# A change to a kernel

A Trainium2 kernel in raw Bass. Each change is traced through the code before it is run; then its result is given, and at the end why.

## The inputs

From the reference program:

~~~python
kernel_name = 'mk_adaln_d2_jaxref_r8_e32f8c'
~~~

The reference program's inputs, by name, type and shape:

~~~text
L0_attn_x: float32 [16, 256, 128]
L0_attn_Wq: float32 [128, 128]
L0_attn_bq: float32 [128]
L0_attn_gq: float32 [128]
L0_attn_betaq: float32 [128]
L0_attn_Wk: float32 [128, 128]
L0_attn_bk: float32 [128]
L0_attn_gk: float32 [128]
L0_attn_betak: float32 [128]
L0_attn_Wv: float32 [128, 128]
L0_attn_bv: float32 [128]
L0_attn_gv: float32 [128]
L0_attn_betav: float32 [128]
L0_attn_Wfq: float32 [128, 128]
L0_attn_bfq: float32 [128]
L0_attn_Wfk: float32 [128, 128]
L0_attn_bfk: float32 [128]
L0_attn_ga: float32 [128]
L0_attn_ba: float32 [128]
L0_attn_W1: float32 [128, 512]
L0_attn_b1: float32 [512]
L0_attn_W2: float32 [512, 128]
L0_attn_b2: float32 [128]
L0_ffn_Wqkv: float32 [6, 128, 3072]
L0_ffn_q_scale: float32 [6, 64]
L0_ffn_k_scale: float32 [6, 64]
L0_ffn_Wo: float32 [6, 1024, 128]
L0_ffn_ln_g: float32 [6, 128]
L0_ffn_ln_b: float32 [6, 128]
L0_ffn_W1: float32 [6, 128, 682]
L0_ffn_b1: float32 [6, 682]
L0_ffn_W2: float32 [6, 341, 128]
L0_ffn_b2: float32 [6, 128]
L0_c: float32 [16, 128]
L0_wmod: float32 [128, 768]
L1_attn_Wq: float32 [128, 1024]
L1_attn_Wkv: float32 [128, 128]
L1_attn_Wout: float32 [1024, 128]
L1_attn_bout: float32 [128]
L1_attn_rel_emb: float32 [32, 16]
L1_ffn_w1: float32 [128, 512]
L1_ffn_b1: float32 [512]
L1_ffn_w2: float32 [512, 128]
L1_ffn_b2: float32 [128]
L1_c: float32 [16, 128]
L1_wmod: float32 [128, 768]
~~~

## The kernel

This version passes the check below. Parts that the changes do not touch are left out, as marked.

~~~python
import concourse.bass as bass
from concourse import mybir
from contextlib import ExitStack
F32 = mybir.dt.float32
BF16 = mybir.dt.bfloat16
F32R = mybir.dt.float32r
ALU = mybir.AluOpType
ACT = mybir.ActivationFunctionType
AX = mybir.AxisListType
D = 128
NB = 16
SEQ = 256
TOK = NB * SEQ
GRP = 512
NGRP = TOK // GRP
SPG = GRP // SEQ
TPG = GRP // D
HEADS = 16
HD = 64
INNER = HEADS * HD
# ... lines 21 to 27 left out
WIN = 32
KEYS = 2 * WIN
# ... lines 30 to 34 left out
def three_passes(nc, out, lhs, rhs, start=True, stop=True):
    nc.tensor.matmul(out, lhs[0], rhs[0], start=start, stop=False)
    nc.tensor.matmul(out, lhs[0], rhs[1], start=False, stop=False)
    return nc.tensor.matmul(out, lhs[1], rhs[0], start=False, stop=stop)
# ... lines 39 to 48 left out
def window_attention(nc, layer, g, w):
    yT, ident, identb, maskb = g.yT, g.ident, g.identb, g.maskb
    HG = HEADS // 2
    PR = HG // 2
    UPS = 4
    UPL = UPS * NB
    WPT = 128 // WIN
    VW = HD + 1
    VDMA = [16 * 8, 16 * 8, 16 * 10, 16 * 10]
    with ExitStack() as ctx:
        sb = lambda n, s, d=F32: ctx.enter_context(nc.sbuf_tensor("wa_" + n, s, d))
        ps = lambda n, *s: ctx.enter_context(nc.psum_tensor("wa_" + n, [128, *s, 512], F32))
# ... lines 61 to 68 left out
        xp = [sb(f"x{n}", [128, SEQ], F32R) for n in ("high", "low")]
# ... lines 70 to 78 left out
        qT = sb("qT", [128, 2, PR, 128])
        kT = sb("kT", [128, 2, PR, WIN + SEQ])
        vt = sb("vt", [128, UPS, 2, PR, VW])
        vv = sb("vv", [128, UPS, WPT, PR, VW])
        pb = sb("pb", [128, 2, PR, 2, KEYS])
        pT = sb("pT", [128, 2, PR, 128])
        nm = sb("nm", [128, 2, 2, PR])
        rs = sb("rs", [128, 2, PR])
        on = sb("on", [128, 2, PR, 2, HD])
        oT = sb("oT", [128, 2, HEADS // 2, 128])
        PJ = [ps("pj0"), ps("pj1")]
        TA, TB = ps("ta"), ps("tb")
        SC, OB = ps("sc", 2), ps("ob", 2)
# ... lines 92 to 94 left out
            def was(self, lag):
                return UPS * self.lead + self.k >= lag
            def has(self, lag):
                return self.was(lag) and (not self.tail or self.k < lag)
            def count(self, per, lag, r):
                here = layer * (UPL * per) + (per * (UPS * self.lead + self.k - lag) + r)
                return here if self.loop is None else here + self.loop * (UPS * per)
# ... lines 102 to 113 left out
            def par(self, lag):
                return (self.k - lag) % 2
            def ring(self, lag):
                return (self.k - lag) % UPS
# ... lines 118 to 448 left out
        self.par = at % 2
    def count(self, per, r, lag=0):
        n = self.base + (per * (self.at - lag) + r)
        return n if self.loop is None else n + self.loop * (per * self.step)
    def has(self, lag):
        return self.loop is not None and self.at >= 1 or self.at >= lag
# ... lines 455 to 457 left out
    def cols(self, start=0, size=GRP):
        if self.loop is None:
            return slice(self.at * GRP + start, self.at * GRP + start + size)
        return bass.ds(self.loop * (GRP * self.step) + (self.at * GRP + start), size)
    def seq(self, q):
        if self.loop is None:
            return slice(self.at * SPG + q, self.at * SPG + q + 1)
        return bass.ds(self.loop * (SPG * self.step) + (self.at * SPG + q), 1)
# ... lines 466 to 470 left out
        for name, lag in order:
# ... lines 472 to 480 left out
def ring_wait(eng, sem, grp, per, lag=2):
# ... lines 482 to 484 left out
def layernorm_modulate(nc, tag, g, dst, scale, bias, from_dram=None):
    with ExitStack() as ctx:
        sb = lambda n, s, d=F32: ctx.enter_context(nc.sbuf_tensor(tag + n, s, d))
        ps = lambda n: ctx.enter_context(nc.psum_tensor(tag + n, [128, GRP], F32))
        sem = phase_semaphores(nc, ctx, tag)
        src = sb("src", [128, 2, TPG, D])
# ... lines 491 to 495 left out
        TA = [ps("ta0"), ps("ta1")]
# ... lines 497 to 501 left out
        with nc.Block() as block:
            if from_dram is not None:
                @block.sync
                def _(sp):
                    tokens = from_dram.rearrange("b (t p) f -> p (b t) f", p=128)
                    def front(u):
                        ring_wait(sp, normed, u, 1)
                        ring_wait(sp, turned, u, 1)
                        t = slice(u.at * TPG, (u.at + 1) * TPG) if u.loop is None else bass.ds(
                            u.loop * (2 * TPG) + u.at * TPG, TPG)
                        sp.dma_start(src[:, u.par], tokens[:, t, :]).then_inc(src_ready[u.par], 16)
                    skewed(sp, LN_ORDER, {"front": front})
# ... lines 514 to 558 left out
            def _(pool):
                def front(u):
                    pool.wait_ge(aggr, u.count(1, 1))
                    nc.gpsimd.tensor_tensor(rstd[:, u.par, :], mv[:, u.par, :, 1], g.eps[:, 0:TPG], ALU.add).then_inc(varp, 1)
                    pool.wait_ge(varp, u.count(1, 1))
                    nc.gpsimd.tensor_tensor(rstd[:, u.par, :], rstd[:, u.par, :], g.mhalf[:, 0:TPG],
                                            ALU.pow).then_inc(rstd_done, 1)
                skewed(pool, LN_ORDER, {"stats": front})
            @block.scalar
            def _(act):
# ... lines 569 to 576 left out
                def back(u):
                    act.wait_ge(back_done, u.count(1, 1))
                    for q in range(SPG):
                        nc.scalar.activation(dst[:, u.cols(q * SEQ, SEQ)], TB[u.par][:, q * SEQ:(q + 1) * SEQ],
                                             ACT.Identity, bias=bias[:, u.seq(q)],
                                             scale=scale[:, u.seq(q)]).then_inc(out_done, 1)
# ... lines 583 to 585 left out
    sb = lambda n, s, d=F32: ctx.enter_context(nc.sbuf_tensor("lw_" + n, s, d))
# ... lines 587 to 596 left out
    xs, loaded = g.lw.xs, g.wa_sems.xs_ready
# ... lines 598 to 600 left out
    fs, loaded = g.lw.fs, g.gm_sems.fs_ready
# ... lines 602 to 611 left out
    lw, loaded = g.lw, g.wa_sems.gated_loaded
# ... lines 613 to 623 left out
def first_attention_weights(nc, g, w):
    with ExitStack() as ctx:
        sem = phase_semaphores(nc, ctx, "fw_")
        loaded, high, pads = sem("loaded"), sem("high"), sem("pads")
        with nc.Block() as block:
            @block.sync
            def _(sp):
                attention_weights_load(sp, 0, g, w, loaded)
                sp.wait_ge(pads, 1)
                shifted_sequence_load(sp, g, 0)
            @block.vector
            def _(dve):
                nc.vector.memset(g.lw.xs[:, 0:1], 0.0)
                nc.vector.memset(g.lw.fs[:, :], 0.0).then_inc(pads, 1)
                full, (hi, lo) = g.lw.wqkv_full, g.lw.wqkv
                dve.wait_ge(loaded, 48)
                nc.vector.tensor_copy(hi[:, :, :], full[:, :, :]).then_inc(high, 1)
                dve.wait_ge(high, 1)
                nc.vector.tensor_tensor(lo[:, :, :], full[:, :, :], hi[:, :, :].bitcast(F32), ALU.subtract)
GM_SEMS = ("w_next", "w_high", "xn_parts", "fs_ready", "fs_turned", "stats", "aggr", "varp", "rstd", "normed", "xn_turned",
           "xn_out", "gate_done", "a_done", "gelu_done", "act_done", "down_done", "y_out")
def gated_mlp(nc, layer, g, w):
    yT, ident = g.yT, g.ident
    with ExitStack() as ctx:
        sb = lambda n, s, d=F32: ctx.enter_context(nc.sbuf_tensor("gm_" + n, s, d))
        ps = lambda n: ctx.enter_context(nc.psum_tensor("gm_" + n, [128, GRP], F32))
# ... lines 650 to 658 left out
        xp = [sb(f"x{n}", [128, GRP], F32R) for n in ("high", "low")]
        gl = sb("gl", [128, 2, GRP])
        hid = sb("hid", [128, 2, GRP])
        TA, TB, Y = ps("ta"), ps("tb"), ps("y")
# ... lines 663 to 682 left out
        with nc.Block() as block:
            @block.sync
            def _(sp):
                attention_weights_load(sp, (layer + 1) % DEPTH, g, w, s.w_next)
                with sp.Fori(0, NGRP - 1) as loop:
                    u = L(1, loop)
                    sp.wait_ge(s.fs_turned, u.n(1, 1, 1))
                    shifted_group_load(sp, g, u)
                sp.wait_ge(s.y_out, L(0).n(1, 1))
                shifted_sequence_load(sp, g, 0)
            @block.tensor
            def _(pe):
# ... lines 695 to 736 left out
            def _(act):
                def norm(u):
# ... lines 739 to 741 left out
                    nc.scalar.activation(xnT[:, :], TB[:, :], ACT.Identity, bias=vec[:, 1:2],
                                         scale=vec[:, 0:1]).then_inc(s.xn_out, 1)
# ... lines 744 to 748 left out
                def multiply(u, turn_later, norm_next, split_next):
                    for j in range(GCH):
# ... lines 751 to 753 left out
                        nc.scalar.activation(gl[0:r, j % 2, :], GT[j % 2][0:r, :], ACT.Gelu,
                                             bias=b1[0:r, 1, j:j + 1]).then_inc(s.gelu_done, 1)
# ... lines 756 to 760 left out
            def _(dve):
                rows = TA[:, :].rearrange("p (t f) -> p t f", t=TPG)
# ... lines 763 to 807 left out
            def _(pool):
                WCOLS = 3 * INNER // (NGRP - 2)
                full, hi, lo = (x[:, :, :].rearrange("p t n -> p (t n)") for x in (g.lw.wqkv_full, *g.lw.wqkv))
                def split_weights(u):
                    here = slice((u.at - 1) * WCOLS, u.at * WCOLS) if u.loop is None else bass.ds(u.loop * WCOLS, WCOLS)
# ... lines 813 to 832 left out
def linear_attention(nc, g, w):
    yT, ident = g.yT, g.ident
    with ExitStack() as ctx:
        sb = lambda n, s, d=F32: ctx.enter_context(nc.sbuf_tensor("la_" + n, s, d))
        ps = lambda n: ctx.enter_context(nc.psum_tensor("la_" + n, [128, GRP], F32))
# ... lines 838 to 863 left out
        nm = sb("nm", [HEADS, SPG])
# ... lines 865 to 885 left out
        with nc.Block() as block:
            @block.sync
            def _(sp):
                for n, v in enumerate((w.Wq, w.Wk, w.Wv)):
                    sp.dma_start(wqkv[:, n, :], v).then_inc(s.loaded, 16)
                for n, v in enumerate((w.Wfq, w.Wfk)):
                    sp.dma_start(wf[:, n, :], v).then_inc(s.loaded, 16)
                for n, v in enumerate((w.bq, w.bk, w.bv, w.gq, w.betaq, w.gk, w.betak, w.bfq, w.bfk, w.ga, w.ba)):
                    sp.dma_start(vec[:, n:n + 1], v.unsqueeze(1)).then_inc(s.loaded, 16)
                for n, v in enumerate((w.gv, w.betav)):
                    sp.dma_start(gvb[:, n, :], v.unsqueeze(0).broadcast_to((128, D))).then_inc(s.loaded, 16)
                for dst, v in ((hmask, w.c_hmask), (hsel, w.c_hsel), (hprobe, w.c_hprobe), (hselT, w.c_hselT)):
                    sp.dma_start(dst[:, :], v).then_inc(s.loaded, 16)
            ALL_LOADED = 16 * 22
            @block.tensor
            def _(pe):
# ... lines 902 to 975 left out
            def _(act):
                act.wait_ge(s.loaded, ALL_LOADED)
                nc.scalar.activation(pk0[:, :], vec[:, 8:9], ACT.Tanh).then_inc(s.pk0_t, 1)
                def project(u):
                    ring_wait(act, s.rowed, u, 3, 1)
                    for n in range(3):
                        act.wait_ge(s.projected, u.count(3, n + 1))
                        nc.scalar.activation(col[:, n, :], A[n][:, :], ACT.Identity,
                                             bias=vec[:, n:n + 1]).then_inc(s.col_out, 1)
                def to_cols(u):
# ... lines 986 to 988 left out
                    for q in range(SPG):
                        nc.scalar.activation(qk[:, u.par, 0, q * SEQ:(q + 1) * SEQ], A[2][:, q * SEQ:(q + 1) * SEQ],
                                             ACT.Identity, bias=vec[:, 4:5], scale=vec[:, 3:4],
                                             accum_out=qsum[:, u.par, q:q + 1]).then_inc(s.qk_out, 1)
                    act.wait_ge(s.coled, u.count(2, 2))
                    nc.scalar.activation(qk[:, u.par, 1, :], A[3][:, :], ACT.Identity, bias=vec[:, 6:7],
                                         scale=vec[:, 5:6]).then_inc(s.qk_out, 1)
                def feature(u):
                    ring_wait(act, s.num_done, u, 2, 1)
                    for n in range(2):
                        act.wait_ge(s.phi_done, u.count(2, n + 1))
                        nc.scalar.activation(phi[:, n, :], B[n][:, :], ACT.Tanh,
                                             bias=vec[:, 7 + n:8 + n]).then_inc(s.tanh_done, 1)
                    act.wait_ge(s.nm_done, u.count(1, 1))
                    ring_wait(act, s.sct_turned, u, 1, 1)
                    for q in range(SPG):
                        nc.scalar.activation(ex[:, q, :], B[2][0:HEADS, q * SEQ:(q + 1) * SEQ], ACT.Exp,
                                             bias=nm[:, q:q + 1], accum_out=tot[:, q:q + 1])
                    nc.scalar.activation(z0[:, :], nm[:, :], ACT.Exp).then_inc(s.exp_done, 1)
                def finish(u):
                    act.wait_ge(s.an_turned, u.count(1, 1))
                    nc.scalar.activation(aT[:, u.cols()], B[1][:, :], ACT.Identity, bias=vec[:, 10:11],
                                         scale=vec[:, 9:10]).then_inc(s.a_out, 1)
                skewed(act, LA_ORDER, {"project": project, "to_cols": to_cols, "feature": feature, "finish": finish})
            @block.vector
            def _(dve):
# ... lines 1015 to 1049 left out
                def weigh(u):
# ... lines 1051 to 1058 left out
                    nc.vector.tensor_tensor(ex[:, :, :], ex[:, :, :], rc[:, :].unsqueeze(2).broadcast_to(
                        (HEADS, SPG, SEQ)), ALU.mult).then_inc(s.ex_done, 1)
# ... lines 1061 to 1071 left out
                def sum_(u):
# ... lines 1073 to 1075 left out
                    nc.vector.scalar_tensor_tensor(out=ks[:, :], in0=sct[:, TPG * HEADS:TPG * HEADS + SPG],
                                                   scalar=pk0[:, 0:1], in1=kv[:, :, D], op0=ALU.mult,
                                                   op1=ALU.add).then_inc(s.ks_done, 1)
# ... lines 1079 to 1084 left out
                def divide(u):
# ... lines 1086 to 1093 left out
                    nc.vector.reciprocal(dn[:, :, :], dn[:, :, :]).then_inc(s.rdn_done, 1)
                    dve.wait_ge(s.rdn_done, u.count(1, 1))
                    for q in range(SPG):
                        nc.vector.tensor_tensor(
# ... lines 1098 to 1100 left out
                            ALU.mult).then_inc(s.ao_done, 1)
# ... lines 1102 to 1110 left out
                def finish(u):
# ... lines 1112 to 1117 left out
                    nc.vector.tensor_tensor(yT[:, u.cols()], yT[:, u.cols()], aT[:, u.cols()], ALU.add).then_inc(s.y_out, 1)
# ... lines 1119 to 1121 left out
            def _(pool):
                pool.wait_ge(s.loaded, ALL_LOADED)
                pool.wait_ge(s.pads, 1)
                def to_rows(u):
                    pool.wait_ge(s.aggr, u.count(1, 1))
                    nc.gpsimd.tensor_tensor(rstd[:, :], mv[:, :, 1], g.eps[:, 0:3 * TPG], ALU.add).then_inc(s.varp, 1)
                    pool.wait_ge(s.varp, u.count(1, 1))
                    nc.gpsimd.tensor_tensor(rstd[:, :], rstd[:, :], g.mhalf[:, 0:3 * TPG], ALU.pow).then_inc(s.rstd_done, 1)
                def to_cols(u):
                    pool.wait_ge(s.normed, u.count(3, 3))
                    ring_wait(pool, s.kv_done, u, 1)
                    nc.gpsimd.tensor_tensor(vt[:, u.par, :, 0:D], row[:, 2, :, :], gvb[:, 0, :].unsqueeze(1).broadcast_to(
                        (128, TPG, D)), ALU.mult).then_inc(s.vt_scaled, 1)
                    pool.wait_ge(s.vt_scaled, u.count(1, 1))
                    nc.gpsimd.tensor_tensor(vt[:, u.par, :, 0:D], vt[:, u.par, :, 0:D], gvb[:, 1, :].unsqueeze(
                        1).broadcast_to((128, TPG, D)), ALU.add).then_inc(s.vt_ready, 1)
                def divide(u):
                    pool.wait_ge(s.aggr2, u.count(1, 1))
                    nc.gpsimd.tensor_tensor(rstd2[:, :], mv2[:, :, 1], g.eps[:, 0:TPG], ALU.add).then_inc(s.varp2, 1)
# ... lines 1141 to 1144 left out
def plain_mlp(nc, tag, g, src, w1_d, b1_d, w2_d, b2_d, gate, skip=None, out_d=None):
    xT, ident = g.xT, g.ident
    with ExitStack() as ctx:
        sb = lambda n, s, d=F32: ctx.enter_context(nc.sbuf_tensor(tag + n, s, d))
        ps = lambda n: ctx.enter_context(nc.psum_tensor(tag + n, [128, GRP], F32))
# ... lines 1150 to 1155 left out
        sm = sb("sm", [128, 2, GRP])
        xo = sb("xo", [128, 2, GRP])
        rows = sb("rows", [128, 2, TPG, D])
        H = [ps(f"h{i}") for i in range(MCH)]
        Y = [ps("y0"), ps("y1")]
        R = [ps("r0"), ps("r1")]
        loaded, up_done, gelu_done, down_done, sum_done, x_out, turned, row_out = map(sem, (
            "loaded", "up_done", "gelu_done", "down_done", "sum_done", "x_out", "turned", "row_out"))
        stored = [sem("stored0"), sem("stored1")]
        order = [("up", 0), ("down", 1)] + ([("turn", 1)] if out_d is None else [("turn", 2)])
        with nc.Block() as block:
            @block.sync
            def _(sp):
                sp.dma_start(w1[:, :], w1_d).then_inc(loaded, 16)
                for j in range(MCH):
                    sp.dma_start(b1[:, j:j + 1], b1_d[j * 128:(j + 1) * 128].unsqueeze(1)).then_inc(loaded, 16)
                sp.dma_start(w2[:, :, :], w2_d.rearrange("(j p) n -> p j n", p=128)).then_inc(loaded, 16)
                sp.dma_start(b2[:, :], b2_d.unsqueeze(1)).then_inc(loaded, 16)
                if out_d is not None:
                    tokens = out_d.rearrange("b (t p) f -> p (b t) f", p=128)
                    def turn(u):
# ... lines 1177 to 1179 left out
                        sp.dma_start(tokens[:, t, :], rows[:, u.par]).then_inc(stored[u.par], 16)
                    skewed(sp, order, {"turn": turn})
                    for sem_ in stored:
                        sp.wait_ge(sem_, 16 * (NGRP // 2))
            @block.tensor
            def _(pe):
# ... lines 1186 to 1199 left out
                def turn(u):
                    pe.wait_ge(x_out, u.count(1, 1))
# ... lines 1202 to 1211 left out
            def _(act):
                act.wait_ge(loaded, 16 * (3 + MCH))
                def up(u):
                    ring_wait(act, down_done, u, 1)
                    for j in range(MCH):
                        act.wait_ge(up_done, u.count(MCH, j + 1))
                        nc.scalar.activation(hid[:, u.par, j, :], H[j][:, :], ACT.Gelu,
                                             bias=b1[:, j:j + 1]).then_inc(gelu_done, 1)
                skewed(act, order, {"up": up})
            @block.vector
            def _(dve):
                dve.wait_ge(loaded, 16 * (3 + MCH))
                def down(u):
                    dve.wait_ge(down_done, u.count(1, 1))
                    ring_wait(dve, x_out, u, 1)
                    if skip is None:
                        nc.vector.tensor_scalar(sm[:, u.par, :], Y[u.par][:, :], b2[:, 0:1], None,
                                                ALU.add).then_inc(sum_done, 1)
                    else:
                        nc.vector.scalar_tensor_tensor(out=sm[:, u.par, :], in0=Y[u.par][:, :], scalar=b2[:, 0:1],
                                                       in1=skip[:, u.cols()], op0=ALU.add,
                                                       op1=ALU.add).then_inc(sum_done, 1)
# ... lines 1234 to 1236 left out
                    for q in range(SPG):
                        here = u.cols(q * SEQ, SEQ)
                        to = xT[:, here] if out_d is None else xo[:, u.par, q * SEQ:(q + 1) * SEQ]
                        last = nc.vector.scalar_tensor_tensor(
                            out=to, in0=sm[:, u.par, q * SEQ:(q + 1) * SEQ], scalar=gate[:, u.seq(q)],
                            in1=xT[:, here], op0=ALU.mult, op1=ALU.add)
                    last.then_inc(x_out, 1)
                def turn(u):
                    dve.wait_ge(turned, u.count(1, 1))
                    if u.at >= 2 or u.loop is not None:
                        dve.wait_ge(stored[u.par], Group(u.at - 2, u.loop, 2).turns(16))
                    nc.vector.tensor_copy(rows[:, u.par].rearrange("p t f -> p (t f)"), R[u.par][:, :]).then_inc(row_out, 1)
                steps = {"down": down}
                if out_d is not None:
                    steps["turn"] = turn
                skewed(dve, order, steps)
class PairSlot:
    UPS = HEADS // 2
    def __init__(self, k, loop=None, tail=False):
        self.k, self.loop = k, loop
        self.tail = tail
        self.lead = NB if tail else 1 if loop is not None else 0
    def has(self, lag):
        u = self.k - lag
        return u >= 0 if self.lead == 0 else u < 0 if self.tail else True
    def was(self, lag):
        return self.lead > 0 or self.k >= lag
    def count(self, per, lag, r):
        here = per * (self.UPS * self.lead + self.k - lag) + r
        return here if self.loop is None else here + self.loop * (self.UPS * per)
    def seqs(self, per, lag, r):
        here = per * (self.lead + (self.k - lag) // self.UPS) + r
        return here if self.loop is None else here + self.loop * per
    def cols(self, lag):
        first = (self.lead + (self.k - lag) // self.UPS) * SEQ
        return slice(first, first + SEQ) if self.loop is None else bass.ds(self.loop * SEQ + first, SEQ)
    def seq(self, lag):
        first = self.lead + (self.k - lag) // self.UPS
        return slice(first, first + 1) if self.loop is None else bass.ds(self.loop + first, 1)
    def pair(self, lag):
# ... lines 1277 to 1290 stand in the diff
        bout = sb("bout", [128, 1])
        emb = sb("emb", [BUCKETS, HEADS])
        hot = sb("hot", [BUCKETS, SPAN])
        ones = sb("ones", [1, HEADS])
        off = sb("off", [1, SPAN])
        swap = sb("swap", [128, 128])
        dist = sb("dist", [HEADS, SPAN])
        hank = sb("hank", [128, HEADS, SEQ])
        bias = sb("bias", [128, HEADS, SPAN])
# ... lines 1300 to 1319 stand in the diff
        def run(eng, slot):
            for k in range(8):
                slot(PairSlot(k))
# ... lines 1323 to 1329 stand in the diff
            def _(sp):
                for dst, src in ((emb[:, :], w.rel_emb), (hot[:, :], w.c_hot), (off[:, :], w.c_off), (swap[:, :], w.c_swap),
                                 (wq[:, :], w.Wq), (wkk[:, 0, :], w.Wkv[:, 0:HD]), (wkk[:, 1, :], w.Wkv[:, 0:HD]),
                                 (wv[:, 0, :], w.Wkv[:, HD:2 * HD]), (wv[:, 1, :], w.Wkv[:, HD:2 * HD]),
                                 (wout[:, :, :], w.Wout.rearrange("(j p) n -> p j n", p=128)),
                                 (bout[:, :], w.bout.unsqueeze(1)), (ones[:, :], w.c_ones)):
                    sp.dma_start(dst, src).then_inc(s.loaded, 16)
# ... lines 1337 to 1345 stand in the diff
                nc.tensor.matmul(PY[0:HEADS, 0:SPAN], emb[:, :], hot[:, :], start=True, stop=False)
                nc.tensor.matmul(PY[0:HEADS, 0:SPAN], ones[:, :], off[:, :], start=False, stop=True).then_inc(s.dist_mm, 1)
                pe.wait_ge(s.spread, 16)
                for n in range(HEADS // 2):
                    if n >= 2:
                        pe.wait_ge(s.swap_out, n - 1)
# ... lines 1352 to 1433 stand in the diff
            def _(act):
# ... lines 1435 to 1482 stand in the diff
                    nc.vector.tensor_copy(bias[:, 2 * n:2 * n + 2, 0:128], two[:, :, 128:256])
# ... lines 1484 to 1518 stand in the diff
        sb = lambda n, s, d=F32: ctx.enter_context(nc.sbuf_tensor("md_" + n, s, d))
        sem = phase_semaphores(nc, ctx, "md_")
        c = sb("c", [NB, 2, D])
        e = sb("e", [NB, 2, D])
        cT = sb("cT", [128, 2, NB])
        wm = sb("wm", [128, 2, 6 * D])
        raw = sb("raw", [128, 2, 6, NB])
        sg = sb("sg", [128, 2, 2, NB])
        pc = ctx.enter_context(nc.psum_tensor("md_pc", [128, 512], F32))
        pm = ctx.enter_context(nc.psum_tensor("md_pm", [128, 512], F32))
        names = "loaded exp_done plus inv silu turned cT_out mod_done raw_out sign mag ready consts bf".split()
        s = type("Sems", (), {n: sem(n) for n in names})
        with nc.Block() as block:
            @block.sync
            def _(sp):
                for l in range(2):
                    sp.dma_start(c[:, l, :], w.c[l]).then_inc(s.loaded, 16)
                    sp.dma_start(wm[:, l, :], w.wmod[l]).then_inc(s.loaded, 16)
                sp.dma_start(g.ident[:, :], w.c_ident).then_inc(s.loaded, 16)
                sp.dma_start(g.band[:, :, :], w.c_band.rearrange("t p k -> p t k")).then_inc(s.loaded, 16)
                sp.dma_start(g.cbase[:, :, :, :], w.c_cbase.rearrange("t p j d -> p t j d")).then_inc(s.loaded, 16)
                sp.dma_start(g.sbase[:, :, :, :], w.c_sbase.rearrange("t p j d -> p t j d")).then_inc(s.loaded, 16)
            @block.scalar
            def _(act):
                act.wait_ge(s.loaded, 128)
                nc.scalar.activation(e[:, :, :], c[:, :, :], ACT.Exp, scale=-1.0).then_inc(s.exp_done, 1)
            @block.vector
            def _(dve):
                nc.vector.memset(g.mhalf[:, :], -0.5)
                nc.vector.memset(g.zero, 0.0)
                nc.vector.memset(g.eps[:, :], EPS).then_inc(s.consts, 1)
                dve.wait_ge(s.loaded, 128)
                nc.vector.tensor_copy(g.identb[:, :], g.ident[:, :])
                nc.vector.tensor_copy(g.maskb[:, :, :, :], g.band[:, :, :].unsqueeze(2).broadcast_to(
                    (128, 2, HEADS // 4, KEYS))).then_inc(s.bf, 1)
                dve.wait_ge(s.exp_done, 1)
                nc.vector.tensor_scalar(e[:, :, :], e[:, :, :], 1.0, None, ALU.add).then_inc(s.plus, 1)
                dve.wait_ge(s.plus, 1)
                nc.vector.reciprocal(e[:, :, :], e[:, :, :]).then_inc(s.inv, 1)
                dve.wait_ge(s.inv, 1)
                nc.vector.tensor_tensor(c[:, :, :], c[:, :, :], e[:, :, :], ALU.mult).then_inc(s.silu, 1)
                dve.wait_ge(s.turned, 1)
                nc.vector.tensor_copy(cT[:, :, :], pc[:, 0:2 * NB].rearrange("p (l b) -> p l b", l=2)).then_inc(s.cT_out, 1)
                dve.wait_ge(s.mod_done, 1)
                nc.vector.tensor_copy(raw[:, :, :, :], pm[:, 0:12 * NB].rearrange(
# ... lines 1564 to 1566 left out
                nc.vector.tensor_scalar(g.mod[:, :, 1::3, :], raw[:, :, 1::3, :], 1.0, None, ALU.add)
                nc.vector.tensor_scalar(sg[:, :, :, :], raw[:, :, 2::3, :], 0.0, 2.0, ALU.is_ge, ALU.mult).then_inc(s.sign, 1)
                nc.vector.tensor_scalar(g.mod[:, :, 2::3, :], raw[:, :, 2::3, :], -1.0, None, ALU.mult).then_inc(s.mag, 1)
# ... lines 1570 to 1574 left out
                nc.vector.tensor_scalar(sg[:, :, :, :], sg[:, :, :, :], -1.0, None, ALU.add).then_inc(s.sign, 1)
                dve.wait_ge(s.sign, 2)
                dve.wait_ge(s.mag, 3)
                nc.vector.tensor_tensor(g.mod[:, :, 2::3, :], raw[:, :, 2::3, :], sg[:, :, :, :], ALU.mult).then_inc(s.ready, 1)
            @block.tensor
            def _(pe):
                pe.wait_ge(s.silu, 1)
                for l in range(2):
                    last = nc.tensor.transpose(pc[:, l * NB:(l + 1) * NB], c[:, l, :], g.ident[0:NB, 0:NB])
                last.then_inc(s.turned, 1)
                pe.wait_ge(s.cT_out, 1)
                for l in range(2):
                    for j in range(6):
                        at = (l * 6 + j) * NB
                        last = nc.tensor.matmul(pm[:, at:at + NB], wm[:, l, j * D:(j + 1) * D], cT[:, l, :], start=True, stop=True)
                last.then_inc(s.mod_done, 1)
def build(nc, a, out):
    with ExitStack() as ctx:
        sb = lambda n, s, d=F32: ctx.enter_context(nc.sbuf_tensor(n, s, d))
        g = type("Shared", (), dict(
            xT=sb("xT", [128, TOK]), yT=sb("yT", [128, TOK]),
            ident=sb("ident", [128, 128]), identb=sb("identb", [128, 128], BF16),
            band=sb("band", [128, 2, KEYS]), maskb=sb("maskb", [128, 2, HEADS // 4, KEYS], BF16),
            cbase=sb("cbase", [128, 2, 2, HD]), sbase=sb("sbase", [128, 2, 2, HD]),
            zero=sb("zero", [128, 1])[:, :], mhalf=sb("mhalf", [128, HEADS]), eps=sb("eps", [128, HEADS]), mod=sb("mod", [128, 2, 6, NB])))
# ... lines 1600 to 1627 left out
def gated_residual(nc, g, gate):
    done = nc.alloc_semaphore("gr_done")
    with nc.Block() as block:
        @block.vector
        def _(dve):
            with dve.Fori(0, NB) as b:
                cols = bass.ds(b * SEQ, SEQ)
                nc.vector.scalar_tensor_tensor(out=g.xT[:, cols], in0=g.yT[:, cols], scalar=gate[:, bass.ds(b, 1)],
                                               in1=g.xT[:, cols], op0=ALU.mult, op1=ALU.add).then_inc(done, 1)
            dve.wait_ge(done, NB)
def shape_constants():
# ... lines 1639 to 1651 left out
    scale = np.tile(base_scale[None, :] ** power[:, None], (1, 2)).astype(f)
# ... lines 1653 to 1682 left out
~~~

## The check

Each version is built for the chip and then run in the instruction-level simulator with its race detector on. The run must end, and the outputs must be finite and agree with the reference within bounds. A version can fail by a data race, a semaphore race, a deadlock, NaN or inf, wrong values, a read of memory that it has not written, or a refusal by the build. The simulator fills memory that was never written with NaN and refuses most reads of bytes that still belong to an earlier tile.

## Change 1, to the kernel above

~~~diff
--- before.py
+++ after.py
@@ -1277,14 +1277,19 @@
         return (self.k - lag) % self.UPS
     def par(self, lag):
         return (self.k - lag) % 2
+    def ring(self, lag):
+        return (self.k - lag) % 4
 def multiquery_attention(nc, g, w):
     xT, hT, ident = g.xT, g.yT, g.ident
     SPAN = 384
+    BLOCKS = [slice(0, 128), slice(128, 384)]
     with ExitStack() as ctx:
         sb = lambda n, s, d=F32: ctx.enter_context(nc.sbuf_tensor("mq_" + n, s, d))
         ps = lambda n: ctx.enter_context(nc.psum_tensor("mq_" + n, [128, 512], F32))
         sem = phase_semaphores(nc, ctx, "mq_")
         wq = sb("wq", [128, INNER])
+        wqp = [sb("wq_" + n, [128, INNER], F32R) for n in ("high", "low")]
+        hp = [sb("h_" + n, [128, TOK], F32R) for n in ("high", "low")]
         wkk = sb("wkk", [128, 2, HD])
         wv = sb("wv", [128, 2, HD])
         wout = sb("wout", [128, HEADS // 2, D])
@@ -1300,20 +1305,20 @@
         qT = sb("qT", [128, 2, SEQ])
         kT = sb("kT", [128, SEQ])
         vT = sb("vT", [128, SEQ])
-        vv = sb("vv", [128, 2, HD + 1])
-        pb = sb("pb", [128, 2, 2, SPAN])
-        nm = sb("nm", [128, 2, 2, 2])
+        vv = sb("vv", [128, 2, HD])
+        pb = sb("pb", [128, 4, 2, SPAN])
+        nm = sb("nm", [128, 4, 2, 2])
+        sm = sb("sm", [128, 4, 2, 2])
+        rs = sb("rs", [128, 2, 2, 2])
         pT = sb("pT", [128, 2, 2, SPAN])
-        rs = sb("rs", [128, 2, 2])
-        on = sb("on", [128, 2, 2, 2, HD])
         oT = sb("oT", [128, 2, SEQ])
         yo = sb("yo", [128, SEQ])
         tick = sb("tick", [128, 2])
         SC = [ps("sc0"), ps("sc1")]
         TR = [ps("tr0"), ps("tr1")]
-        PV, PQ, PO, PY = ps("pv"), ps("pq"), ps("po"), ps("py")
-        names = ("loaded dist_mm dist_out stored spread swapped swap_out pads ones q_done k_out q_out vT_done vT_out v_turned "
-                 "v_out score_done max_done exp_done p_turned p_out pv_done rs_done norm_done o_turned o_out "
+        PQ, PV, PO, PY = ps("pq"), ps("pv"), ps("po"), ps("py")
+        names = ("loaded dist_mm dist_out stored spread swapped swap_out wq_split h_split q_done k_out q_out "
+                 "vT_done vT_out v_turned v_out score_done max_done exp_done rs_done norm_done p_turned p_out pv_done o_out "
                  "y_done yo_done x_out").split()
         s = type("Sems", (), {n: sem(n) for n in names})
         NLOAD = 12
@@ -1323,7 +1328,7 @@
             with eng.Fori(0, NB - 1) as loop:
                 for k in range(8):
                     slot(PairSlot(k, loop))
-            for k in range(5):
+            for k in range(6):
                 slot(PairSlot(k, tail=True))
         with nc.Block() as block:
             @block.sync
@@ -1337,9 +1342,21 @@
                 sp.wait_ge(s.dist_out, 1)
                 sp.dma_start(w.scratch, dist[:, :]).then_inc(s.stored, 16)
                 sp.wait_ge(s.stored, 16)
-                src = w.scratch[:, 0:SEQ].unsqueeze(0)
                 sp.dma_start(hank[:, :, :], bass.AP(tensor=w.scratch.tensor, offset=0,
                                                     ap=[[1, 128], [SPAN, HEADS], [1, SEQ]])).then_inc(s.spread, 16)
+            @block.gpsimd
+            def _(pool):
+                zero = lambda n: g.zero.broadcast_to((128, n))
+                pool.wait_ge(s.loaded, 16 * NLOAD)
+                nc.gpsimd.tensor_tensor(wqp[0][:, :], wq[:, :], zero(INNER), ALU.add).then_inc(s.wq_split, 1)
+                pool.wait_ge(s.wq_split, 1)
+                nc.gpsimd.tensor_tensor(wqp[1][:, :], wq[:, :], wqp[0][:, :].bitcast(F32), ALU.subtract).then_inc(s.wq_split, 1)
+                with pool.Fori(0, NB) as n:
+                    here = bass.ds(n * SEQ, SEQ)
+                    nc.gpsimd.tensor_tensor(hp[0][:, here], hT[:, here], zero(SEQ), ALU.add).then_inc(s.h_split, 1)
+                    pool.wait_ge(s.h_split, n * 2 + 1)
+                    nc.gpsimd.tensor_tensor(hp[1][:, here], hT[:, here], hp[0][:, here].bitcast(F32),
+                                            ALU.subtract).then_inc(s.h_split, 1)
             @block.tensor
             def _(pe):
                 pe.wait_ge(s.loaded, 16 * NLOAD)
@@ -1352,82 +1369,69 @@
                     nc.tensor.matmul(SC[n % 2][:, :], swap[:, :], hank[:, 2 * n:2 * n + 2, :].rearrange(
                         "p a b -> p (a b)"), start=True, stop=True).then_inc(s.swapped, 1)
                 pe.wait_ge(s.swap_out, HEADS // 2)
-                pe.wait_ge(s.ones, 1)
+                pe.wait_ge(s.wq_split, 2)
                 def slot(u):
+                    if u.has(4):
+                        pe.wait_ge(s.norm_done, u.count(1, 4, 1))
+                        for e in range(2):
+                            if u.was(5):
+                                pe.wait_ge(s.p_out, u.count(2, 5, e + 1))
+                            for c in range(3):
+                                last = nc.tensor.transpose(TR[e][:, c * 128:(c + 1) * 128],
+                                                           pb[:, u.ring(4), e, c * 128:(c + 1) * 128], ident[:, :])
+                            last.then_inc(s.p_turned, 1)
                     if u.has(0):
                         if u.was(1):
                             pe.wait_ge(s.q_out, u.count(1, 1, 1))
                         if u.k == 0:
+                            pe.wait_ge(s.h_split, u.seqs(2, 0, 2))
                             nc.tensor.matmul(PQ[:, SEQ:2 * SEQ], wkk[:, :, :].rearrange("p a b -> p (a b)"),
                                              hT[:, u.cols(0)], start=True, stop=True)
                         elif u.k == 1:
                             pe.wait_ge(s.k_out, u.seqs(1, 1, 1))
-                        nc.tensor.matmul(PQ[:, 0:SEQ], wq[:, u.k * 128:(u.k + 1) * 128], hT[:, u.cols(0)],
-                                         start=True, stop=True).then_inc(s.q_done, 1)
+                        three_passes(nc, PQ[:, 0:SEQ], [x[:, u.k * 128:(u.k + 1) * 128] for x in wqp],
+                                     [x[:, u.cols(0)] for x in hp]).then_inc(s.q_done, 1)
+                    if u.has(5):
+                        if u.k == 5:
+                            pe.wait_ge(s.v_out, u.seqs(1, 5, 1))
+                        if u.was(6):
+                            pe.wait_ge(s.o_out, u.count(1, 6, 1))
+                        pe.wait_ge(s.p_out, u.count(2, 5, 2))
+                        for e in range(2):
+                            nc.tensor.matmul(PV[64 * e:64 * e + 64, 0:SEQ], vv[:, 0, :], pT[:, u.par(5), e, 0:SEQ],
+                                             start=True, stop=False)
+                        for e in range(2):
+                            last = nc.tensor.matmul(PV[64 * e:64 * e + 64, 128:SEQ], vv[:, 1, :],
+                                                    pT[:, u.par(5), e, SEQ:SPAN], start=False, stop=True)
+                        last.then_inc(s.pv_done, 1)
                     if u.has(1):
                         pe.wait_ge(s.q_out, u.count(1, 1, 1))
                         if u.k == 1:
                             pe.wait_ge(s.k_out, u.seqs(1, 1, 1))
-                        for e in range(2):
-                            if u.was(2):
-                                pe.wait_ge(s.max_done, u.count(2, 2, e + 1))
-                            r = slice(64 * e, 64 * e + 64)
-                            nc.tensor.matmul(SC[e][:, 0:128], qT[r, u.par(1), 0:128], kT[r, 0:128], start=True, stop=True)
-                            nc.tensor.matmul(SC[e][:, 128:384], qT[r, u.par(1), 128:256], kT[r, :], start=True,
+                        if u.was(2):
+                            pe.wait_ge(s.max_done, u.count(2, 2, 2))
+                        rows = [slice(64 * e, 64 * e + 64) for e in range(2)]
+                        for r, out in zip(rows, SC):
+                            nc.tensor.matmul(out[:, 0:128], qT[r, u.par(1), 0:128], kT[r, 0:128], start=True, stop=True)
+                        for r, out in zip(rows, SC):
+                            nc.tensor.matmul(out[:, 128:384], qT[r, u.par(1), 128:256], kT[r, :], start=True,
                                              stop=True).then_inc(s.score_done, 1)
-                    if u.has(2):
-                        for e in range(2):
-                            pe.wait_ge(s.exp_done, u.count(2, 2, e + 1))
-                            if u.was(3):
-                                pe.wait_ge(s.p_out, u.count(2, 3, e + 1))
-                            for c in range(3):
-                                last = nc.tensor.transpose(TR[e][:, c * 128:(c + 1) * 128],
-                                                           pb[:, u.par(2), e, c * 128:(c + 1) * 128], ident[:, :])
-                            last.then_inc(s.p_turned, 1)
-                    if u.has(3):
-                        if u.k == 3:
-                            pe.wait_ge(s.v_out, u.seqs(1, 3, 1))
-                        if u.was(4):
-                            pe.wait_ge(s.norm_done, u.count(1, 4, 1))
-                        for e in range(2):
-                            pe.wait_ge(s.p_out, u.count(2, 3, e + 1))
-                            p = pT[:, u.par(3), e, :]
-                            o = [(2 * e + t) * (HD + 1) for t in range(2)]
-                            nc.tensor.matmul(PV[:, o[0]:o[0] + HD + 1], p[:, 0:128], vv[:, 0, :], start=True, stop=True)
-                            nc.tensor.matmul(PV[:, o[1]:o[1] + HD + 1], p[:, 128:256], vv[:, 0, :], start=True, stop=False)
-                            last = nc.tensor.matmul(PV[:, o[1]:o[1] + HD + 1], p[:, 256:384], vv[:, 1, :], start=False, stop=True)
-                        last.then_inc(s.pv_done, 1)
-                    if u.k == 0 and u.has(0):
-                        if u.was(5):
-                            pe.wait_ge(s.o_out, u.count(1, 5, 1))
-                        nc.tensor.matmul(PO[:, SEQ:2 * SEQ], wv[:, :, :].rearrange("p a b -> p (a b)"), hT[:, u.cols(0)], start=True,
+                    if u.k == 2 and not u.tail:
+                        if u.was(8):
+                            pe.wait_ge(s.v_out, u.seqs(1, 8, 1))
+                        nc.tensor.matmul(PO[:, 0:SEQ], wv[:, :, :].rearrange("p a b -> p (a b)"), hT[:, u.cols(0)], start=True,
                                          stop=True).then_inc(s.vT_done, 1)
-                    if u.k == 2 and u.has(2) and not u.tail:
-                        pe.wait_ge(s.vT_out, u.seqs(1, 2, 1))
-                        if u.was(5):
-                            pe.wait_ge(s.o_out, u.count(1, 5, 1))
+                    if u.k == 3 and not u.tail:
+                        pe.wait_ge(s.vT_out, u.seqs(1, 3, 1))
                         for t in range(2):
-                            last = nc.tensor.transpose(PO[:, SEQ + t * 128:SEQ + (t + 1) * 128], vT[:, t * 128:(t + 1) * 128],
-                                                       ident[:, :])
+                            last = nc.tensor.transpose(PO[:, t * 128:(t + 1) * 128], vT[:, t * 128:(t + 1) * 128], ident[:, :])
                         last.then_inc(s.v_turned, 1)
-                    if u.has(4):
-                        pe.wait_ge(s.norm_done, u.count(1, 4, 1))
-                        if u.was(5):
-                            pe.wait_ge(s.o_out, u.count(1, 5, 1))
-                        if u.k == 0 and not u.tail:
-                            pe.wait_ge(s.vT_out, u.seqs(1, 0, 1))
-                        if u.k in (2, 4) and not u.tail:
-                            pe.wait_ge(s.v_out, u.seqs(1, u.k, 1))
-                        for t in range(2):
-                            last = nc.tensor.transpose(PO[:, t * 128:(t + 1) * 128], on[:, u.par(4), t, :, :].rearrange(
-                                "p e d -> p (e d)"), ident[:, :])
-                        last.then_inc(s.o_turned, 1)
-                    if u.has(5):
-                        j = u.pair(5)
-                        pe.wait_ge(s.o_out, u.count(1, 5, 1))
+                    if u.has(6):
+                        j = u.pair(6)
+                        pe.wait_ge(s.o_out, u.count(1, 6, 1))
                         if j == 0 and not (u.lead == 0):
-                            pe.wait_ge(s.yo_done, u.seqs(1, 5, 0))
-                        last = nc.tensor.matmul(PY[:, 0:SEQ], wout[:, j, :], oT[:, u.par(5), :], start=(j == 0), stop=(j == 7))
+                            pe.wait_ge(s.yo_done, u.seqs(1, 6, 0))
+                        last = nc.tensor.matmul(PY[:, 0:SEQ], wout[:, j, :], oT[:, u.par(6), :], start=(j == 0), stop=(j == 7))
                         last.then_inc(s.y_done, 1)
                 run(pe, slot)
             @block.scalar
@@ -1435,48 +1439,41 @@
                 act.wait_ge(s.dist_mm, 1)
                 nc.scalar.activation(dist[:, :], PY[0:HEADS, 0:SPAN], ACT.Copy).then_inc(s.dist_out, 1)
                 def slot(u):
-                    if u.has(0):
-                        act.wait_ge(s.q_done, u.count(1, 0, 1))
-                        if u.was(2):
-                            act.wait_ge(s.score_done, u.count(2, 2, 2))
-                        nc.scalar.activation(qT[:, u.par(0), :], PQ[:, 0:SEQ], ACT.Copy,
-                                             scale=-HD ** -0.5).then_inc(s.q_out, 1)
-                        if u.k == 0:
-                            if u.was(1):
-                                act.wait_ge(s.score_done, u.count(2, 1, 2))
-                            nc.scalar.activation(kT[:, :], PQ[:, SEQ:2 * SEQ], ACT.Copy).then_inc(s.k_out, 1)
-                    if u.has(1):
+                    if u.has(4):
                         for e in range(2):
-                            for t in range(2):
-                                c = slice(0, 128) if t == 0 else slice(128, 384)
-                                act.wait_ge(s.max_done, u.count(2, 1, e + 1))
-                                last = nc.scalar.activation(pb[:, u.par(1), e, c], pb[:, u.par(1), e, c], ACT.Exp,
-                                                            bias=nm[:, u.par(1), e, t:t + 1], scale=-1.0)
-                            last.then_inc(s.exp_done, 1)
+                            act.wait_ge(s.p_turned, u.count(2, 4, e + 1))
+                            if u.was(6):
+                                act.wait_ge(s.pv_done, u.count(1, 6, 1))
+                            nc.scalar.activation(pT[:, u.par(4), e, :], TR[e][:, 0:SPAN], ACT.Copy).then_inc(s.p_out, 1)
                     if u.has(2):
                         for e in range(2):
-                            act.wait_ge(s.p_turned, u.count(2, 2, e + 1))
-                            if u.was(4):
-                                act.wait_ge(s.pv_done, u.count(1, 4, 1))
-                            nc.scalar.activation(pT[:, u.par(2), e, :], TR[e][:, 0:SPAN], ACT.Copy).then_inc(s.p_out, 1)
+                            act.wait_ge(s.max_done, u.count(2, 2, e + 1))
+                            for t, c in enumerate(BLOCKS):
+                                last = nc.scalar.activation(pb[:, u.ring(2), e, c], pb[:, u.ring(2), e, c], ACT.Exp,
+                                                            bias=nm[:, u.ring(2), e, t:t + 1], scale=-1.0,
+                                                            accum_out=sm[:, u.ring(2), e, t:t + 1])
+                            last.then_inc(s.exp_done, 1)
                     if u.k == 0 and u.has(0):
-                        act.wait_ge(s.vT_done, u.seqs(1, 0, 1))
-                        nc.scalar.activation(vT[:, :], PO[:, SEQ:2 * SEQ], ACT.Copy).then_inc(s.vT_out, 1)
+                        act.wait_ge(s.q_done, u.count(1, 0, 1))
+                        if u.was(1):
+                            act.wait_ge(s.score_done, u.count(2, 1, 2))
+                        act.wait_ge(s.q_out, u.count(1, 0, 1))
+                        nc.scalar.activation(kT[:, :], PQ[:, SEQ:2 * SEQ], ACT.Copy).then_inc(s.k_out, 1)
+                    if u.has(5):
+                        act.wait_ge(s.pv_done, u.count(1, 5, 1))
+                        if u.was(7):
+                            act.wait_ge(s.y_done, u.count(1, 7, 1))
+                        nc.scalar.activation(oT[:, u.par(5), :], PV[:, 0:SEQ], ACT.Copy).then_inc(s.o_out, 1)
                     if u.k == 2 and not u.tail:
-                        act.wait_ge(s.v_turned, u.seqs(1, 2, 1))
-                        if u.was(3):
-                            act.wait_ge(s.pv_done, u.count(1, 3, 1))
-                        nc.scalar.activation(vv[:, :, 0:HD], PO[:, SEQ:2 * SEQ].rearrange(
-                            "p (t d) -> p t d", t=2)[:, :, 0:HD], ACT.Copy).then_inc(s.v_out, 1)
-                    if u.has(4):
-                        act.wait_ge(s.o_turned, u.count(1, 4, 1))
-                        if u.was(6):
-                            act.wait_ge(s.y_done, u.count(1, 6, 1))
-                        nc.scalar.activation(oT[:, u.par(4), :], PO[:, 0:SEQ], ACT.Copy).then_inc(s.o_out, 1)
+                        act.wait_ge(s.vT_done, u.seqs(1, 2, 1))
+                        nc.scalar.activation(vT[:, :], PO[:, 0:SEQ], ACT.Copy).then_inc(s.vT_out, 1)
+                    if u.k == 4 and not u.tail:
+                        act.wait_ge(s.v_turned, u.seqs(1, 4, 1))
+                        nc.scalar.activation(vv[:, :, :], PO[:, 0:SEQ].rearrange("p (t d) -> p t d", t=2)[:, :, 0:HD],
+                                             ACT.Copy).then_inc(s.v_out, 1)
                 run(act, slot)
             @block.vector
             def _(dve):
-                nc.vector.memset(vv[:, :, HD:HD + 1], 1.0).then_inc(s.ones, 1)
                 for n in range(HEADS // 2):
                     dve.wait_ge(s.swapped, n + 1)
                     two = SC[n % 2][:, :].rearrange("p (a b) -> p a b", a=2)
@@ -1484,35 +1481,41 @@
                     nc.vector.tensor_copy(bias[:, 2 * n:2 * n + 2, 128:384], two).then_inc(s.swap_out, 1)
                 dve.wait_ge(s.swap_out, HEADS // 2)
                 def slot(u):
+                    if u.has(0):
+                        dve.wait_ge(s.q_done, u.count(1, 0, 1))
+                        if u.was(2):
+                            dve.wait_ge(s.score_done, u.count(2, 2, 2))
+                        nc.vector.tensor_scalar(qT[:, u.par(0), :], PQ[:, 0:SEQ], -HD ** -0.5, None,
+                                                ALU.mult).then_inc(s.q_out, 1)
+                    if u.has(3):
+                        dve.wait_ge(s.exp_done, u.count(2, 3, 2))
+                        if u.was(5):
+                            dve.wait_ge(s.norm_done, u.count(1, 5, 1))
+                        nc.vector.reciprocal(rs[:, u.par(3), :, :], sm[:, u.ring(3), :, :]).then_inc(s.rs_done, 1)
+                        dve.wait_ge(s.rs_done, u.count(1, 3, 1))
+                        for e in range(2):
+                            for t, c in enumerate(BLOCKS):
+                                last = nc.vector.tensor_scalar(pb[:, u.ring(3), e, c], pb[:, u.ring(3), e, c],
+                                                               rs[:, u.par(3), e, t:t + 1], None, ALU.mult)
+                        last.then_inc(s.norm_done, 1)
                     if u.has(1):
                         for e in range(2):
                             h = 2 * u.pair(1) + e
                             dve.wait_ge(s.score_done, u.count(2, 1, e + 1))
-                            if u.was(3):
-                                dve.wait_ge(s.p_turned, u.count(2, 3, e + 1))
+                            if u.was(5):
+                                dve.wait_ge(s.p_turned, u.count(2, 5, e + 1))
                             nc.vector.memset(tick[:, e:e + 1], 0.0)
-                            for t in range(2):
-                                c = slice(0, 128) if t == 0 else slice(128, 384)
+                            for t, c in enumerate(BLOCKS):
                                 last = nc.vector.tensor_tensor_reduce(
-                                    out=pb[:, u.par(1), e, c], in0=SC[e][:, c], in1=bias[:, h, c], scale=1.0,
-                                    scalar=3e38, op0=ALU.add, op1=ALU.min, accum_out=nm[:, u.par(1), e, t:t + 1])
+                                    out=pb[:, u.ring(1), e, c], in0=SC[e][:, c], in1=bias[:, h, c], scale=1.0,
+                                    scalar=3e38, op0=ALU.add, op1=ALU.min, accum_out=nm[:, u.ring(1), e, t:t + 1])
                             last.then_inc(s.max_done, 1)
-                    if u.has(3):
-                        ov = PV[:, 0:4 * (HD + 1)].rearrange("p (e t d) -> p e t d", e=2, t=2)
-                        dve.wait_ge(s.pv_done, u.count(1, 3, 1))
-                        nc.vector.reciprocal(rs[:, :, :], ov[:, :, :, HD]).then_inc(s.rs_done, 1)
-                        dve.wait_ge(s.rs_done, u.count(1, 3, 1))
-                        if u.was(5):
-                            dve.wait_ge(s.o_turned, u.count(1, 5, 1))
-                        nc.vector.tensor_tensor(on[:, u.par(3)].rearrange("p t e d -> p e t d"), ov[:, :, :, 0:HD],
-                                                rs[:, :, :].unsqueeze(3).broadcast_to((128, 2, 2, HD)),
-                                                ALU.mult).then_inc(s.norm_done, 1)
-                    if u.has(5) and u.pair(5) == 7:
-                        dve.wait_ge(s.y_done, u.count(1, 5, 1))
-                        nc.vector.tensor_scalar(yo[:, :], PY[:, 0:SEQ], bout[:, 0:1], w.gate[:, u.seq(5)], ALU.add,
+                    if u.has(6) and u.pair(6) == 7:
+                        dve.wait_ge(s.y_done, u.count(1, 6, 1))
+                        nc.vector.tensor_scalar(yo[:, :], PY[:, 0:SEQ], bout[:, 0:1], w.gate[:, u.seq(6)], ALU.add,
                                                 ALU.mult).then_inc(s.yo_done, 1)
-                        dve.wait_ge(s.yo_done, u.seqs(1, 5, 1))
-                        nc.vector.tensor_tensor(xT[:, u.cols(5)], xT[:, u.cols(5)], yo[:, :], ALU.add).then_inc(s.x_out, 1)
+                        dve.wait_ge(s.yo_done, u.seqs(1, 6, 1))
+                        nc.vector.tensor_tensor(xT[:, u.cols(6)], xT[:, u.cols(6)], yo[:, :], ALU.add).then_inc(s.x_out, 1)
                 run(dve, slot)
 def modulation(nc, g, w):
     with ExitStack() as ctx:
~~~

### Trace

1. Hunks in order.
 - PairSlot gains `ring(lag)`, modulo 4, and `BLOCKS` names two column ranges.
 - New SBUF: `wqp` (2 x 4 KiB), `hp` (2 x 16 KiB), `sm`. Reshaped: `pb` and `nm` to four slots, `rs` to two, `vv` loses its ones column. `on` goes.
 - PSUM order becomes PQ, PV, PO, PY. Semaphores `pads`, `ones`, `o_turned` go; `wq_split`, `h_split` come. The tail runs 6 slots.
 - A gpsimd block splits `wq` and `hT`.
 - PE: transposes move to lag 4, PV to lag 5, output to lag 6; q takes three F32R passes; V runs at k = 2 and 3.
 - ACT: exp gains `accum_out=sm`, `oT` comes from PV, V copies move. DVE: takes `qT`, normalises `pb` at lag 3.

2. Space. PSUM: SC 2, TR 2, PQ, PV, PO, PY make 8 banks, as before. SBUF growth is about 46 KiB per partition. The printed tensors add up to roughly 150 KiB, `xT` and `yT` included, against about 208 KiB usable. Whether `g.lw` is still allocated then is in left-out lines, so the total cannot be formed; no printed line shows an overflow.

3. Pool split. `g.zero` is filled by `nc.vector.memset(g.zero, 0.0)` in modulation and is a [128, 1] view, so the broadcast to 1024 or 256 is read-only and defined. All Pool operands are SBUF. The read of `wqp[0]` follows `pool.wait_ge(s.wq_split, 1)`. In trip n the wait is 2n+1: if the subtract of trip n-1 were late, the count would be only 2n, so the wait needs both. Trip 0 waits for 1, trip 15 for 31. PE waits for `wq_split` 2, and at k = 0 for `u.seqs(2, 0, 2)`: 2 in the prologue, 4 on the first loop trip, 32 on the last. Those are exactly the finished halves of that sequence.

4. PQ. At k = 0 K goes to columns 256:512, then q to 0:256 with start=True. Does that clear harm K? The Trainium skill's PSUM page says only bits are cleared, not data, and K is complete in one matmul. Could two engines read the bank at once? DVE reads it after `q_done`; ACT reads K only after `act.wait_ge(s.q_out, u.count(1, 0, 1))`, which is after DVE. PE's q at k = 1 waits for both `q_out` and `k_out`. The K matmul of the next sequence follows the `q_out` wait at lag 1. The bank has one user at a time.

5. qT and kT. DVE overwrites `qT` parity after `score_done` of lag 2. ACT overwrites `kT` after `score_done` count(2, 1, 2), meaning pair 7 of the previous sequence. PE at k = 0 needs no `k_out` for that score, so there is no circular wait there.

6. Scores. The order is now SC0 left, SC1 left, SC0 right, SC1 right. The two row tiles go to different banks, so the row-tile warning is not met. `max_done` count(2, 2, 2) covers both banks before either is rewritten. The increment of e = 0 comes before that of e = 1, and matmuls complete in program order, so DVE's e+1 counts are sound.

7. The `pb` ring. Unit 0: DVE writes at slot 1, ACT exponentiates at slot 2, DVE scales at slot 3, PE transposes at slot 4. Unit 4 takes the same slot at slot 5, where DVE waits for `p_turned` count(2, 5, e+1): 1, then 2, which is unit 0. `nm` of unit 0 was read by ACT before the `exp_done` that DVE observed at slot 3. `sm` of unit 4 is written at slot 6 after `max_done` of slot 5, which DVE issues after having passed `rs_done` of unit 0. Eight is a multiple of 4, so the ring continues across loop trips.

8. Normalisation. `rs` has two parities; the write waits for `norm_done` of lag 5, two units before the one at lag 3. The scalar read follows `rs_done`. Is the sum right? Each row has a separate block sum over 128 or 256 keys, and each block gets its own reciprocal. Since `nm` is the minimum and scale is -1, each sum is at least about 1, so no reciprocal is infinite.

9. Transposes and PV. pT columns 0:256 hold keys 0..127 for queries 0..255; 256:384 hold keys 128..255 for queries 128..255. The first PV pair covers 0:SEQ, the second adds to 128:SEQ. Does the e = 1 start=True clear e = 0's bits before its accumulation? The PSUM page puts the zero region at the written 32-partition quadrants: e = 0 owns quadrants 0 and 1, e = 1 owns 2 and 3. The bits of e = 0 stay set, and the addition is an addition. Both halves share one bank, but they are different column tiles, which that page permits.

10. V. PE at k = 2 waits for the previous `v_out`: `seqs(1, 8, 1)` at lead 1, loop 0 is 1 + (-1) + 1 = 1. ACT copies vT at k = 2, PE transposes at k = 3, ACT writes `vv` at k = 4, PE reads it at k = 5 after `v_out` count lead + 1. Does the write at k = 4 meet the previous sequence's pair 7, whose PV also falls at k = 4? ACT has already passed `act.wait_ge(s.pv_done, u.count(1, 5, 1))` in that slot, so that read is finished. `vv` has no ones column left to fill, and all 64 columns are written.

11. Output. `oT` partitions come out as 64e + d, the layout `wout` expects. PV is rewritten after `o_out` of lag 6; `oT` parity after `y_done` of lag 7. PY is restarted at k = 6 after `yo_done` of `seqs(1, 6, 0)`, which is 1 on the first loop trip. DVE finishes at k = 5: `seq(6)` there is lead - 1, so 0 first and 15 in the tail. The tail's k = 5 is what gives pair 7 at lag 6, hence 6 slots.

12. Is there a cycle? Slot k of PE needs earlier DVE and ACT slots: `norm_done`, `p_out`, `o_out`, `max_done`, `q_out` all come from k-1. DVE at k needs PE at k and ACT's `exp_done` from k-1. ACT at k needs PE at k, DVE's `max_done` from k-1, and at k = 0 DVE's first step `q_out`. PE at slot k never waits for slot k of another engine, so every chain goes back in time. In the tail `has` stops each lag at the last unit, and no V step runs.

13. Left-over names. No wait on `ones`, `pads` or `o_turned` remains in the hunks; the memset of the ones column and its wait went together. `src` was unused. The F32R operands come from `wqp` and `hp`, both produced by instructions writing F32R; the dropped low-by-low product is tiny.

14. Weighing. No fault was found. The riskiest new access is the pair of accumulating matmuls in one PV bank, closed by the per-quadrant zero region and the `64 * e` output slices; next is the `vv` rewrite, closed by the `pv_done` wait. The remaining doubts are the unseen SBUF total and whether the builder takes the 64-column fp32 tiles. The forecast is that the version passes.

Verdict before the run: it passes the check (chance of passing: 82 in 100).

### Result

The version passed the check. It also gave the right result on a Trainium2 chip.

## Why change 1 passed

A near version failed with a data race:

~~~text
RaceCondition: Single-core race (core 0)
WRITE(mq_rs) without proper synchronization with prior op READ(mq_rs) which is DVE instruction #8754, but this WRITE is only synchronized with DVE instructions through #8753.
Prior Instruction I-9933 : DVE TensorScalarPtr wait:S[mq_rs_done]>=R[DVE_tmp_9829] out=[dt.float32@mq_pb_set:[[3072, 128], [1, 128]]] in=[dt.float32@mq_pb_set:[[3072, 128], [1, 128]], dt.float32@mq_rs_set:[[4, 128], [1, 1]]] op0=AluOpType.mult reverse0=False op1=AluOpType.bypass reverse1=False apply_transpose=False is_tensor_scalar_addr=False is_scalar_tensor_tensor=False is_tensor_tensor_scan=False negate_second_output=False 
[cut]
~~~

From that version to this one:

~~~diff
--- before.py
+++ after.py
@@ -1310,5 +1310,5 @@
         nm = sb("nm", [128, 4, 2, 2])
         sm = sb("sm", [128, 4, 2, 2])
-        rs = sb("rs", [128, 2, 2])
+        rs = sb("rs", [128, 2, 2, 2])
         pT = sb("pT", [128, 2, 2, SPAN])
         oT = sb("oT", [128, 2, SEQ])
@@ -1490,10 +1490,12 @@
                     if u.has(3):
                         dve.wait_ge(s.exp_done, u.count(2, 3, 2))
-                        nc.vector.reciprocal(rs[:, :, :], sm[:, u.ring(3), :, :]).then_inc(s.rs_done, 1)
+                        if u.was(5):
+                            dve.wait_ge(s.norm_done, u.count(1, 5, 1))
+                        nc.vector.reciprocal(rs[:, u.par(3), :, :], sm[:, u.ring(3), :, :]).then_inc(s.rs_done, 1)
                         dve.wait_ge(s.rs_done, u.count(1, 3, 1))
                         for e in range(2):
                             for t, c in enumerate(BLOCKS):
                                 last = nc.vector.tensor_scalar(pb[:, u.ring(3), e, c], pb[:, u.ring(3), e, c],
-                                                               rs[:, e, t:t + 1], None, ALU.mult)
+                                                               rs[:, u.par(3), e, t:t + 1], None, ALU.mult)
                         last.then_inc(s.norm_done, 1)
                     if u.has(1):
~~~

The easiest place to break is `rs`, the reciprocals that four `tensor_scalar` instructions read as per-partition scalars. DVE writes the next unit's reciprocals one slot later.

Here `rs` is `[128, 2, 2, 2]`. The reciprocal writes `rs[:, u.par(3), :, :]` after `dve.wait_ge(s.norm_done, u.count(1, 5, 1))`. That wait covers all four reads of the unit two back, the last user of the same parity, since `norm_done` sits on the last of them.

The near version had one `[128, 2, 2]` buffer and no such wait. Its message names that pair's kind: a DVE WRITE of `mq_rs` against a READ by TensorScalarPtr #8754, synchronised only through #8753. The rule comes from the message: an earlier place on the same DVE queue did not count as order.

In this version's full slots PE waits for `norm_done` at lag 4 before issuing q, and DVE waits for `q_done` before the reciprocal. That chain vanishes in the tail, where `has(0)` is false. So the near version's race was likely the first tail reciprocal against the last loop slot, whose `rs_done` wait uses a register; the cut message does not confirm this. The new wait also stands in the tail, since `u.was(5)` holds there.

The trace in hindsight. Step 8 decided it: it names the two parities and the `norm_done` wait at lag 5, which is what the near version lacked. Step 14 ranked the PV accumulation and the `vv` rewrite as riskier, but both closures agree with the code.

Step 2 is false in "about 46 KiB": `wqp` adds 8, `hp` 32 and `pb` 6 KiB, and removing `on` frees 2, so growth is about 44 KiB. Its total rested on left-out allocations. The pass settles both doubts left in step 14: the SBUF fit and the acceptance of the 64-column tiles. The chip run gave the right result too.

To carry over. When a per-unit scalar buffer is rewritten by the same DVE queue that reads it, find the wait on the last reader's increment for that slot, and check it again in the tail, where waits of other stages disappear.
